# A change to a kernel

A Trainium2 kernel in raw Bass. Each change is traced through the code before it is run; then its result is given, and at the end why.

## The inputs

From the reference program:

~~~python
kernel_name = 'mk_perceiver_d1_seqx_r4_199f71'
~~~

The reference program's inputs, by name, type and shape:

~~~text
x: float32 [32, 64, 512]
ctx_2048: float32 [32, 256, 512]
mask_BxS2_bk0: bool [32, 256]
L0_attn_wq_a_w: float32 [384, 512]
L0_attn_wq_a_b: float32 [384]
L0_attn_q_norm_w: float32 [384]
L0_attn_wq_b_w: float32 [3072, 384]
L0_attn_wq_b_b: float32 [3072]
L0_attn_wkv_a_w: float32 [192, 512]
L0_attn_wkv_a_b: float32 [192]
L0_attn_kv_norm_w: float32 [128]
L0_attn_wkv_b_w: float32 [4096, 128]
L0_attn_wo_w: float32 [512, 2048]
L0_attn_wo_b: float32 [512]
L0_ffn_gate_w: float32 [512, 8]
L0_ffn_up_w: float32 [512, 2048]
L0_ffn_down_w: float32 [2048, 512]
L0_ffn_expert_weight: float32 [512, 512]
L0_ffn_ln_gamma: float32 [512]
L0_ffn_ln_beta: float32 [512]
~~~

## The kernel

This version passes the check below. Parts that the changes do not touch are left out, as marked.

~~~python
from contextlib import ExitStack
import concourse.bass as bass
from concourse import mybir
F32 = mybir.dt.float32
F32R = mybir.dt.float32r
BF16 = mybir.dt.bfloat16
U8 = mybir.dt.uint8
U16 = mybir.dt.uint16
ALU = mybir.AluOpType
ACT = mybir.ActivationFunctionType
AX_X = mybir.AxisListType.X
P = 128
BATCH, SEQ, HID, CTX = 32, 64, 512, 256
TOK = BATCH * SEQ
PAIRS = TOK // P
KH = HID // P
HEADS, QLR, KVLR, NOPE, ROPE, VD = 16, 384, 128, 128, 64, 128
KQ = QLR // P
# ... lines 19 to 27 left out
BIG = 1e30
def mm3(nc, out, lhs, rhs, first=True, last=True):
    (lh, ll), (rh, rl) = lhs, rhs
    nc.tensor.matmul(out, lh, rl, start=first, stop=False)
    nc.tensor.matmul(out, ll, rh, start=False, stop=False)
    return nc.tensor.matmul(out, lh, rh, start=False, stop=last)
def bcast_rows(ap, rows=P):
    return ap.rearrange("(a d) -> a d", a=1).broadcast_to([rows, ap.shape[0]])
# ... lines 36 to 40 left out
BYTES = {F32: 4, F32R: 4, BF16: 2, U8: 1, U16: 2}
def room(shape, dt=F32):
    n = BYTES[dt]
    for d in shape[1:]:
        n *= d
    return -(-n // 32) * 32
class Area:
    def __init__(self, nc, stage, at, end):
        self.nc, self.stage, self.at, self.end = nc, stage, at, end
    def __call__(self, name, shape, dt=F32):
        t = self.nc.alloc_sbuf_tensor_at(self.stage + "_" + name, shape, dt, offset=self.at)
        self.at += room(shape, dt)
        assert self.at <= self.end, (name, self.at, self.end)
        return t
    def pair(self, name, shape):
        return self(name + "_hi", shape, F32R), self(name + "_lo", shape, F32R)
WQ_COLS = HEADS * QKD
RAW_A, RAW_B = 2 * HEADS * P + KQ * WQ_COLS + 6 * HID, 10 * HID
OVER_X = 10
class Memory:
    def __init__(self, nc):
        def at(name, shape, offset, dt=F32):
            return nc.alloc_sbuf_tensor_at("m_" + name, shape, dt, offset=offset)
        low = -(-nc.sbuf_base // 64) * 64
        base, top = low + 7168, 229344
        self.low = Area(nc, "m", low, base)
        end = top - 1792
        kept = Area(nc, "m", end, top)
        self.vec_rows, self.vec_cols = kept("vec_rows", [VECTORS + HP, P]), kept("vec_cols", [P, VECTORS])
        self.ident = kept("ident", [P, P])
# ... lines 71 to 76 stand in the diff
        self.raw = at("raw", [P, RAW_A + RAW_B], base)
        self.keys_raw = self.raw[:, 0:HEADS * P].rearrange("p (h c) -> p h c", h=HEADS)
        self.values_raw = self.raw[:, HEADS * P:2 * HEADS * P].rearrange("p (h c) -> p h c", h=HEADS)
        self.wq_raw = self.raw[:, 2 * HEADS * P:2 * HEADS * P + KQ * WQ_COLS].rearrange("p (k n) -> p k n", k=KQ)
        self.out_raw = self.raw[:, 2 * HEADS * P + KQ * WQ_COLS:].rearrange("p (h n) -> p h n", h=HEADS)
        unit = [P, 6 * HEADS // 4 * 32]
        self.sc, self.pT_hi = at("sc", unit, base), at("pT_hi", unit, base, F32R)
        self.pT, self.pT_lo = at("pT", unit, base + room(unit)), at("pT_lo", unit, base + room(unit), F32R)
        self.by_sin1 = at("by_sin1", [P, 4 * P], base + 2 * room(unit))
        assert 2 * room(unit) + room([P, 4 * P]) <= half
        self.oT_hi = at("oT_hi", [P, HEADS // 4, 4 * P], base + half, F32R)
        self.wq_lo = at("wq_lo", [P, KQ, WQ_COLS], base + 2 * half, F32R)
        self.wvo_lo = at("wvo_lo", [P, HEADS, HID], base + 2 * half + wq, F32R)
        tail = base + 2 * half + wq + wvo
        self.x_tiles = tail - OVER_X * tile
        ctx = tail + (PAIRS - OVER_X) * tile
        self.loads = Area(nc, "m", tail, ctx)
        self.contexts = Area(nc, "x", ctx, ctx + 8 * KH * tile)
        self.rest = Area(nc, "x", ctx + 8 * KH * tile, end)
        self.wq_hi = at("wq_hi", [P, KQ, WQ_COLS], ctx, F32R)
        self.wvo_hi = at("wvo_hi", [P, HEADS, HID], ctx + wq, F32R)
        a = ctx + wq + wvo
        self.after = (a, end)
# ... lines 100 to 103 left out
        self.up = weight("up", [P, KH, INTER], ctx, base + 2 * half)
        self.down = weight("down", [P, KI, HID], ctx + wq, base + 2 * half + wq)
        up = room([P, KH, INTER])
        quad, part, z_in = 4 * tile, KH // 2 * room([P, 4 * P]), room([P, 4, ZW + ROPE])
        self.x2 = [over("x2_0", [P, 4, HID], tail), over("x2_1", [P, 4, HID], a)]
        self.xn = over("xn", [P, HID], tail + z_in)
        ex = room([P, KH, NEXP + HID])
        ex_at = a + quad
        self.ex = weight("ex", [P, KH, NEXP + HID], ex_at, ex_at + ex)
        self.h = over("h", [P, 2, 512], low)
        start, slots = ex_at + 2 * ex, 6 * tile
        self.hT = ([over(f"hT_hi{n}", [P, 4 * P], start + n * tile, F32R) for n in range(6)],
                   [over(f"hT_lo{n}", [P, 4 * P], base + n * tile, F32R) for n in range(6)])
        self.y = [over("y0", [P, HID], tail + quad), over("y1", [P, HID], base + slots),
                  over("y2", [P, HID], low + 2 * tile), over("y3", [P, HID], base + slots + tile)]
        self.gamma = over("gamma", [P, HID], start + slots)
        self.beta = over("beta", [P, HID], start + slots + tile)
        xnT_hi = over("xnT_hi", [P, KH, 4 * P], start + slots + 2 * tile, F32R)
        assert start + slots + 2 * tile + quad <= end
        at_lo = base + 2 * half + up
        xnT_lo = over("xnT_lo", [P, 2, (ctx + up - at_lo) // 4], at_lo, F32R)
        self.xnT = (xnT_hi, xnT_lo[:, :, 0:part // 4].rearrange("p a (k n) -> p a k n", k=KH // 2))
        free = Area(nc, "f", low + 3 * tile + 5 * room([P, 6 * HEADS // 4]), base)
        self.stats, self.mv = ([free(f"{name}{n}", [P, 4, width]) for n in range(2)] for name, width in (("stats", 6), ("mv", 2)))
        self.ve, self.rstd = ([free(f"{name}{n}", [P, 4]) for n in range(2)] for name in ("ve", "rstd"))
        self.top, self.scale = free("top", [P, 4, 8]), free("scale", [P, 4])
class Banks:
    def __init__(self, nc, ctx):
        (self.turn0, self.free, self.score, self.prob, self.turn1, self.read, self.z0, self.z1) = (
            ctx.enter_context(nc.psum_tensor("b_" + n, [P, 512], F32))
            for n in "turn0 free score prob turn1 read z0 z1".split())
        self.ring = [self.turn0, self.free, self.score, self.prob]
def stage_x(nc, ctx, A, scratch, mem, banks, w):
    sb, pair = mem.rest, mem.rest.pair
    x_all = nc.alloc_sbuf_tensor_at("x_x_all", [P, PAIRS, HID], F32, offset=mem.x_tiles)
    RING = 4
    ctxT = mem.contexts("ctxT", [P, RING, KH, 2 * CTX])
    ctx_in = mem.contexts("ctx_in", [P, RING, KH, HID])
    ident = mem.ident
# ... lines 143 to 150 stand in the diff
    pT = sb("pT", [P, CTX // P, P])
    xn1 = sb("xn1", [P, HID])
    xnT1 = [pair("xnT1a", [P, KH, P]), pair("xnT1b", [P, KH, P])]
    zbuf = sb("zbuf", [P, 2, ZB])
    zblk = zbuf[:, :, 0:ZB - KVLR].rearrange("p a (r k j) -> p a r k j", r=QUADS, k=ZBLK - 1)
    zb = sb("zb", [P, 2, ZW])
    neg_half = mem.neg_half
    junk = sb("junk", [P, QLR])
    rope_tmp = sb("rope_tmp", [P, 2, ROPE])
    small = sb("small", [P, 2 * ROPE + ZW + KVLR])
    cos, sin = small[:, 0:ROPE], small[:, ROPE:2 * ROPE]
    qkv_b, kv_w = small[:, 2 * ROPE:2 * ROPE + ZW], small[:, 2 * ROPE + ZW:]
    stats = [sb("stats0", [P, 6]), sb("stats1", [P, 6])]
    mean_var = [sb("mean_var0", [P, 2]), sb("mean_var1", [P, 2])]
    var_eps = [sb("var_eps0", [P, 1]), sb("var_eps1", [P, 1])]
    rstd = [sb("rstd0", [P, 1]), sb("rstd1", [P, 1])]
    shift = [sb("shift0", [P, 1]), sb("shift1", [P, 1])]
    negmax = sb("negmax", [P, 1])
    esum = sb("esum", [P, 1])
    rinv = sb("rinv", [P, 1])
    rvalid = sb("rvalid", [P, 1])
    ssq = sb("ssq", [P, 2])
    q_var = sb("q_var", [P, 2])
    q_rstd = sb("q_rstd", [P, 2])
    b_turn0, b_turn1, b_score, b_prob, b_read = banks.turn0, banks.turn1, banks.score, banks.prob, banks.read
    b_z = [banks.z0, banks.z1]
# ... lines 177 to 190 stand in the diff
    def has(p):
        return 0 <= p < PAIRS
    def slots(slot):
        for p in range(PAIRS):
            slot(p, p % 2)
    def write_z(eng, p, par):
        eng.wait_ge(s["z_kv"], p + 1)
        eng.wait_ge(s["z_rope"], p + 1)
        eng.wait_ge(s["q_scaled"], p + 1)
        eng.dma_start(z_t[p], zbuf[:, par]).then_inc(s[f"z_stored{par}"], 16)
    def sync(sp):
        def load_x(p):
            if p >= XR:
                sp.wait_ge(s[f"x_loaded{p % XR}"], 16 * (p // XR))
            sp.dma_start(x_all[:, p], x_t[p]).then_inc(s[f"x_loaded{p % XR}"], 16)
        def load_ctxT(p):
            if p >= RING:
                sp.wait_ge(s["scored"], p - RING + 1)
            sp.dma_start(ctxT[:, p % RING], A["ctx_turned"][p]).then_inc(s[f"ctxT_loaded{p % RING}"], 16)
        def load_ctx(p):
            if p >= RING:
                sp.wait_ge(s["read"], p - RING + 1)
            sp.dma_start(ctx_in[:, p % RING], A["ctx_rows"][p]).then_inc(s[f"ctx_loaded{p % RING}"], 16)
        def store_z(p, par):
            write_z(sp, p, par)
        def store_x1(first, n, done):
            sp.wait_ge(s["x1_done"], first + n)
            sp.dma_start(x1_t[first:first + n].rearrange("t p d -> p t d"), x_all[:, first:first + n]).then_inc(s[done], 16)
        def slot(p, par):
            if has(p + 6):
                load_x(p + 6)
            if has(p + 4):
                load_ctxT(p + 4)
            if has(p + 3):
                load_ctx(p + 3)
            if p == 2:
                w.load_vectors(sp)
            if p == 10:
                w.load_keys(sp)
            for c in range(w.QUERY_LOADS):
                if p == QUERIES_AT[c]:
                    w.load_queries(sp, c)
            if p == PAIRS - 3:
                store_x1(0, OVER_X, "x1_first")
            if p == PAIRS - 2:
                w.load_values(sp)
            if p == PAIRS - 1:
                sp.wait_ge(s["x1_first"], 16)
                w.load_last(sp)
# ... lines 240 to 252 stand in the diff
        load_x(3)
        load_ctxT(2)
        load_ctx(1)
        load_x(4)
        sp.dma_start(w_raw[:], A["w_latent"].rearrange("(k p) n -> p k n", p=P)).then_inc(s["w_loaded"], 16)
# ... lines 258 to 263 stand in the diff
    def gpsimd(pool):
        g = nc.gpsimd
        held = pool.alloc_register("x_pool_held")
        g.memset(ident[:], 0.0).then_inc(s["pool_setup"], 1)
        g.memset(neg_half[:], -0.5).then_inc(s["consts"], 1)
        g.memset(mem.eps[:], 1e-5).then_inc(s["consts"], 1)
# ... lines 270 to 276 stand in the diff
            pool.wait_ge(s[f"eps{k}"], p + 1)
            g.tensor_tensor(rstd[k][:], var_eps[k][:], neg_half[:, 0:1], ALU.pow).then_inc(s[f"rstd{k}"], 1)
            n = count(pool, held, p + 1)
            pool.wait_ge(s["consts"], 3)
            pool.wait_ge(s[f"rstd{k}"], n)
            g.tensor_scalar(shift[k][:], mean_var[k][:, 0:1], rstd[k][:], -1.0, ALU.mult, ALU.mult).then_inc(s[f"shift{k}"], 1)
        def latent_rstd(p):
            pool.wait_ge(s["q_scaled"], p)
            pool.wait_ge(s["z_kv"], p)
            pool.wait_ge(s["q_var"], 2 * (p + 1))
            g.tensor_tensor(q_rstd[:], q_var[:], neg_half[:, 0:2], ALU.pow).then_inc(s["q_rstd"], 1)
        def rotate(p, par):
            k, h = zb[:, par, QLR + KVLR:ZW], ROPE // 2
            pool.wait_ge(s["small_loaded"], 16)
            pool.wait_ge(s["z_rope"], p)
            pool.wait_ge(s["z_biased"], 2 * (p + 1))
            g.tensor_tensor(rope_tmp[:, 0, :], k, cos, ALU.mult).then_inc(s["z_parts"], 1)
            g.tensor_tensor(rope_tmp[:, 1, 0:h], k[:, h:ROPE], sin[:, 0:h], ALU.mult).then_inc(s["z_parts"], 1)
            g.tensor_tensor(rope_tmp[:, 1, h:ROPE], k[:, 0:h], sin[:, h:ROPE], ALU.mult).then_inc(s["z_parts"], 1)
            pool.wait_ge(s[f"z_stored{par}"], 8 * (p - par))
            pool.wait_ge(s["z_parts"], 3 * (p + 1))
            twice = [rope_tmp[:, n, :].rearrange("p (q j) -> p q j", j=BLK).unsqueeze(1).broadcast_to([P, 2, 2, BLK]) for n in range(2)]
            g.tensor_tensor(zblk[:, par, :, KQ].rearrange("p (d q) j -> p d q j", d=2), twice[0], twice[1],
                            ALU.add).then_inc(s["z_rope"], 1)
        def slot(p, par):
            if has(p + 2):
                rstd_of(0, p + 2)
            if has(p - 4):
                latent_rstd(p - 4)
# ... lines 306 to 316 stand in the diff
        a = nc.scalar
        flat = "p k n -> p (k n)"
        def norm(k, p, dst, src):
            act.wait_ge(s[f"shift{k}"], p + 1)
            act.wait_ge(s[f"turned{k}"], p)
            a.activation(dst[:], src, ACT.Identity, scale=rstd[k][:], bias=shift[k][:]).then_inc(s[f"norm{k}"], 1)
        def turned0(p):
            act.wait_ge(s["turned0"], p + 1)
            act.wait_ge(s["scored"], p)
            a.copy(xnT0[:].rearrange(flat), b_turn0[:]).then_inc(s["xT0"], 1)
        def turned1_hi(p, par):
            act.wait_ge(s["turned1"], p + 1)
            if not isinstance(p, int) or p >= 2:
                act.wait_ge(s["z_made"], 2 * (p - 1))
            a.copy(xnT1[par][0][:].rearrange(flat), b_turn1[:]).then_inc(s["xT1_hi"], 1)
        def exp(p):
# ... lines 333 to 339 stand in the diff
            a.copy(pT[:].rearrange(flat), b_prob[:, 0:CTX]).then_inc(s["pT"], 1)
        def squares(p, par):
            act.wait_ge(s["z_biased"], 2 * (p + 1))
            act.wait_ge(s["q_var"], 2 * p)
            a.activation(junk[:], zb[:, par, 0:QLR], ACT.Square, accum_out=ssq[:, 0:1]).then_inc(s["squared"], 1)
            act.wait_ge(s["squared"], 2 * p + 1)
            a.activation(junk[:, 0:KVLR], zb[:, par, QLR:QLR + KVLR], ACT.Square, accum_out=ssq[:, 1:2]).then_inc(s["squared"], 1)
        def scale_q(p, par):
            act.wait_ge(s["q_rstd"], p + 1)
            act.wait_ge(s[f"z_stored{par}"], 8 * (p - par))
            a.activation(zblk[:, par, :, 0:KQ], zb[:, par, 0:QLR].rearrange("p (k r j) -> p r k j", k=KQ, r=QUADS), ACT.Copy,
                         scale=q_rstd[:, 0:1]).then_inc(s["q_scaled"], 1)
        def slot(p, par):
            if has(p - 1):
                turned_probs(p - 1)
            if has(p + 1):
                norm(0, p + 1, xn0, x_all[:, p + 1])
            if has(p - 4):
                squares(p - 4, par)
            exp(p)
            if has(p - 4):
                scale_q(p - 4, par)
            if has(p - 2):
                turned1_hi(p - 2, par)
            if has(p + 1):
                turned0(p + 1)
            if has(p - 1):
                norm(1, p - 1, xn1, x_all[:, p - 1])
            if has(p - 4):
# ... lines 369 to 374 left out
    def vector(dve):
# ... lines 376 to 380 left out
        def var(k, p, src):
            n = count(dve, held, p + 1)
            v.bn_stats(stats[k][:], src).then_inc(s[f"stats{k}"], 1)
            dve.wait_ge(s["x_loaded0"], 16)
# ... lines 385 to 388 left out
            if k == 0:
                v.tensor_scalar(var_eps[k][:], mean_var[k][:, 1:2], float(HID), HID * 1e-5, ALU.mult, ALU.add).then_inc(s["eps0"], 1)
            else:
                v.tensor_scalar(var_eps[k][:], mean_var[k][:, 1:2], 1e-5, None, ALU.add).then_inc(s["eps1"], 1)
# ... lines 393 to 395 left out
        def latent_var(p):
            dve.wait_ge(s["q_rstd"], p)
            dve.wait_ge(s["squared"], 2 * (p + 1))
            for n, width in enumerate((QLR, KVLR)):
                v.tensor_scalar(q_var[:, n:n + 1], ssq[:, n:n + 1], 1.0 / width, 1e-6, ALU.mult, ALU.add).then_inc(s["q_var"], 1)
        def latent_kv(p, par):
            dve.wait_ge(s["q_rstd"], p + 1)
            dve.wait_ge(s[f"z_stored{par}"], 8 * (p - par))
            v.scalar_tensor_tensor(zbuf[:, par, ZB - KVLR:], zb[:, par, QLR:QLR + KVLR], q_rstd[:, 1:2], kv_w,
                                   ALU.mult, ALU.mult).then_inc(s["z_kv"], 1)
        def turned1_lo(p, par):
            dve.wait_ge(s["xT1_hi"], p + 1)
            if not isinstance(p, int) or p >= 2:
                dve.wait_ge(s["z_made"], 2 * (p - 1))
# ... lines 410 to 417 stand in the diff
            dve.wait_ge(s["inverted"], p + 1)
            dve.wait_ge(s["maxed"], p + 1)
            dve.wait_ge(s["x1_done"], p)
            v.scalar_tensor_tensor(rvalid[:], negmax[:], BIG / 2, rinv[:], ALU.is_lt, ALU.mult).then_inc(s["validated"], 1)
        def residual(p):
            dve.wait_ge(s["read"], p + 1)
            dve.wait_ge(s["validated"], p + 1)
            v.scalar_tensor_tensor(x_all[:, p], b_read[:], rvalid[:], x_all[:, p], ALU.mult, ALU.add).then_inc(s["x1_done"], 1)
            dve.wait_ge(s["x_loaded0"], 16)
            dve.wait_ge(s["x1_done"], p + 1)
            var(1, p, x_all[:, p])
        def bias(p, par):
            for n in range(2):
                dve.wait_ge(s["small_loaded"], 16)
# ... lines 432 to 437 left out
                v.tensor_tensor(zb[:, par, cols], b_z[n][:, 0:ZH], qkv_b[:, cols], ALU.add).then_inc(s["z_biased"], 1)
        def slot(p, par):
            maximum(p)
            if has(p + 2):
                first_var(p + 2)
            if has(p - 4):
                latent_var(p - 4)
            if has(p - 1):
                residual(p - 1)
            if has(p - 2):
                turned1_lo(p - 2, par)
            validate(p)
            if has(p - 4):
                latent_kv(p - 4, par)
            if has(p - 3):
                bias(p - 3, 1 - par)
            if p == PAIRS - 3:
                w.columns(dve)
            if p == 2:
                dve.wait_ge(s["w_hi"], 1)
# ... lines 458 to 465 stand in the diff
    def tensor(pe):
        t = nc.tensor
        def turn(dst, src, n=KH):
            for k in range(n):
                last = t.transpose(dst[:, P * k:P * k + P], src[:, P * k:P * k + P], ident[:])
            return last
        def turn0(p):
            pe.wait_ge(s["norm0"], p + 1)
            pe.wait_ge(s["xT0"], p)
            turn(b_turn0, xn0).then_inc(s["turned0"], 1)
        def turn1(p):
            pe.wait_ge(s["norm1"], p + 1)
            pe.wait_ge(s["xT1_lo"], p)
            turn(b_turn1, xn1).then_inc(s["turned1"], 1)
        def project(p, par):
            (xnT1_hi, xnT1_lo) = xnT1[par]
            pe.wait_ge(s["xT1_lo"], p + 1)
            if isinstance(p, int) and p == 0:
                pe.wait_ge(s["w_lo"], 1)
            for n in range(2):
                pe.wait_ge(s["z_biased"], 2 * p)
                cols = slice(ZH * n, ZH * n + ZH)
                for k in range(KH):
                    mm = mm3(nc, b_z[n][:, 0:ZH], (xnT1_hi[:, k], xnT1_lo[:, k]), (w_hi[:, k, cols], w_lo[:, k, cols]),
                             k == 0, k == KH - 1)
# ... lines 491 to 509 stand in the diff
            pe.wait_ge(s[f"ctx_loaded{p % RING}"], 16 * (p // RING + 1))
            pe.wait_ge(s["x1_done"], p)
            chunks = CTX // P
            for c in range(chunks):
                for b in range(2):
                    rows = slice(SEQ * b, SEQ * b + SEQ)
                    mm = t.matmul(b_read[rows], pT[:, c, rows], ctx_in[:, p % RING, chunks * b + c],
                                  start=c == 0, stop=c == chunks - 1)
            mm.then_inc(s["read"], 1)
        def slot(p, par):
            score(p)
            if has(p - 1):
                read(p - 1)
            if p >= PAIRS - 2:
                w.fill_bias(pe, HEADS // 2 * (p - PAIRS + 2), HEADS // 2 * (p - PAIRS + 3))
            if has(p - 2):
                turn1(p - 2)
            if has(p + 1):
                turn0(p + 1)
            if has(p - 3):
                project(p - 3, 1 - par)
            pe.wait_ge(s["exped"], p + 1)
            pe.wait_ge(s["pT"], p)
            turn(b_prob, probs, CTX // P).then_inc(s["p_turned"], 1)
            if p == PAIRS - 3:
                w.turn_vectors(pe)
        pe.wait_ge(s["consts"], 3)
# ... lines 537 to 542 left out
    def over(eng):
        for par in range(2):
            eng.wait_ge(s[f"z_stored{par}"], 8 * PAIRS)
    return dict(sync=sync, gpsimd=gpsimd, scalar=scalar, vector=vector, tensor=tensor,
                tiles_stored=tiles_stored, over=over, s=s)
def stage_m(nc, ctx, A, scratch, mem, banks, w, x):
    NP_COLS = HEADS * NOPE
    T4 = 4
    TT = T4 * P
    GROUPS = PAIRS // T4
    HU = 4
    UNITS = HEADS // HU
    PE_COLS = HU * ROPE
    QB = SEQ // 2
    BLOCKS = 6 * HU
    PARTS = P // QB
    assert PARTS == QUADS and QB == BLK
    def sem_set(names):
        return {n: ctx.enter_context(nc.semaphore("m_" + n)) for n in names.split()}
    wq_hi, wq_lo, wvo_hi, wvo_lo = mem.wq_hi, mem.wq_lo, mem.wvo_hi, mem.wvo_lo
    q_bias, rope_bias, ident, causal = mem.q_bias, mem.rope_bias, mem.ident, mem.causal
    load, low, sb = mem.loads, mem.low, Area(nc, "m", *mem.after)
    z_in = load("z_in", [P, PARTS * T4, ZBLK, BLK])
    wo_b = load("wo_b", [P, HID])
    by_sin, swapped = [low("by_sin", [P, TT]), mem.by_sin1], low("swapped", [P, TT])
    cos, sin = low("cos", [P, 2 * P]), low("sin", [P, 2 * P])
    tops, mx, adds, es, rs = (low(n, [P, 2, 3, HU]) for n in "tops mx adds es rs".split())
    x1 = sb("x1", [P, T4, HID])
    oT_lo = sb("oT_lo", [P, HU, TT], F32R)
    kv_hi, kv_lo = sb.pair("kv", [P, T4, KVLR])
    keys_all = sb("keys", [P, 2, T4, PARTS, QB])
    qT = sb("qT", [P, HU, TT])
    qpe = sb("qpe", [P, HU // 2, TT])
    zT_hi = sb("zT_hi", [P, KQ, TT], F32R)
    zT = nc.alloc_sbuf_tensor_at("m_zT", [P, KQ, TT], F32, offset=sb.at)
    zT_lo = sb("zT_lo", [P, KQ, TT], F32R)
    kv_raw = sb("kv_raw", [P, T4, KVLR])
# ... lines 580 to 602 left out
    s = sem_set("x1_loaded x1_biased tables x2_stored setup consts "
                "zq_turned zq_hi zq_lo k_turned0 k_turned1 kv_hi kv_lo rope_made by_sin swapped by_cos "
                "qpe_done q_made q_done scored s_turned masked maxed topped shifted exped added totalled inverted normed p_turned "
# ... lines 606 to 626 left out
    def sync(sp):
        def load_tables():
            sp.dma_start(cos[:], A["rope_cos_turned"]).then_inc(s["tables"], 16)
            sp.dma_start(sin[:], A["rope_sin_turned"]).then_inc(s["tables"], 16)
            sp.dma_start(wo_b[:], bcast_rows(A["L0_attn_wo_b"])).then_inc(s["tables"], 16)
# ... lines 632 to 671 left out
    def gpsimd(pool):
# ... lines 673 to 675 left out
        for c in range(PARTS):
            rows = causal[part(c)].rearrange("p (h k) -> p h k", k=QB)
            q.affine_select(out=rows, in_=rows, compare_op=ALU.is_ge, fill=-BIG, base=0,
                            pattern=[[0, HU], [-1, QB]], channel_multiplier=1).then_inc(s["consts"], 1)
        pool.wait_ge(s["consts"], PARTS)
        def rope_add(u, m):
            pool.wait_ge(s["by_cos"], 2 * u + m + 1)
            pool.wait_ge(s["swapped"], 64 * (2 * u + m + 1))
            q.tensor_tensor(qpe[:, m], qpe[:, m], swapped[:], ALU.add).then_inc(s["qpe_done"], 1)
        def bias_x1(g):
            pool.wait_ge(s["x1_loaded"], 16 * PARTS * (g + 1))
            for j in range(T4):
                q.tensor_tensor(x1[:, j], x1[:, j], wo_b[:], ALU.add).then_inc(s["x1_biased"], 1)
        def mask(u):
            pool.wait_ge(s["s_turned"], 2 * (u + 1))
            own = sc[:].rearrange("p (b w n) -> p b w n", b=2, w=3)[:, :, 0::2]
            q.tensor_tensor(own, own, causal[:].unsqueeze(1).unsqueeze(1).broadcast_to([P, 2, 2, HU * QB]),
                            ALU.add).then_inc(s["masked"], 1)
        def norm(u):
            pool.wait_ge(s["inverted"], u + 1)
            e = sc[:].rearrange("p (n k) -> p n k", k=QB)
            q.tensor_tensor(e, e, rs[:].rearrange("p b w h -> p (b w h)").unsqueeze(2).broadcast_to([P, BLOCKS, QB]),
                            ALU.mult).then_inc(s["normed"], 1)
# ... lines 699 to 711 left out
    def scalar(act):
# ... lines 713 to 722 left out
        def q_part(n, u, h):
            act.wait_ge(s["q_made"], 4 * u + h + 1)
            act.wait_ge(s["scored"], u)
            a.activation(qT[:, h], b_q[h % 2][:], ACT.Identity,
                         bias=q_bias[:, HU * n + h:HU * n + h + 1]).then_inc(s["q_done"], 1)
        def probs(u):
# ... lines 729 to 736 left out
        def exp(u):
            act.wait_ge(s["shifted"], u + 1)
            a.activation(sc[:], sc[:], ACT.Exp, scale=SCALE).then_inc(s["exped"], 1)
        def slot(g, n, u, values_hi):
# ... lines 741 to 748 left out
            if runs(g, n, 1):
                probs(u - 1)
# ... lines 751 to 760 left out
        return dict(latent=latent, exp=exp,
                    groups=lambda values_hi: slots(act, lambda g, n, u: slot(g, n, u, values_hi)), q_part=q_part,
                    probs=probs, out=out)
    def vector(dve):
# ... lines 765 to 782 left out
        def rotate(n, u, m):
            def times(table, dst, done):
                v.scalar_tensor_tensor(dst.rearrange("p (b q) -> p b q", b=2),
                                       b_r[m][:].rearrange("p (b q) -> p b q", b=2),
                                       rope_bias[:, HU // 2 * n + m:HU // 2 * n + m + 1],
                                       table[:].unsqueeze(1).broadcast_to([P, 2, 2 * P]), ALU.add, ALU.mult).then_inc(s[done], 1)
# ... lines 789 to 794 left out
        def probs(u):
# ... lines 796 to 812 left out
        def over_keys(u, own, both, op, done, behind):
            v.tensor_reduce(both[:].rearrange("p b w h -> p (b w h)"), sc[:].rearrange("p (n k) -> p n k", k=QB), AX_X, op).then_inc(s[done], 1)
            dve.wait_ge(s[done], u + 1)
            v.tensor_copy(own[:, :, 0], both[:, :, 0]).then_inc(s[behind], 1)
            v.tensor_tensor(own[:, :, 1:3], both[:, :, 1].unsqueeze(2).broadcast_to([P, 2, 2, HU]),
                            both[:, :, 2].unsqueeze(2).broadcast_to([P, 2, 2, HU]), op).then_inc(s[behind], 1)
        def shift(u):
            dve.wait_ge(s["masked"], u + 1)
            over_keys(u, mx, tops, ALU.max, "maxed", "topped")
            dve.wait_ge(s["topped"], 2 * (u + 1))
            rows = sc[:].rearrange("p (n k) -> p n k", k=QB)
            v.tensor_tensor(rows, rows, mx[:].rearrange("p b w h -> p (b w h)").unsqueeze(2).broadcast_to([P, BLOCKS, QB]),
                            ALU.subtract).then_inc(s["shifted"], 1)
        def invert(u):
            dve.wait_ge(s["exped"], u + 1)
            dve.wait_ge(s["normed"], u)
            over_keys(u, es, adds, ALU.add, "added", "totalled")
            dve.wait_ge(s["totalled"], 2 * (u + 1))
            v.reciprocal(rs[:], es[:]).then_inc(s["inverted"], 1)
        def residual(g, u, i):
# ... lines 833 to 836 left out
            v.tensor_tensor(x1[:, i], b_w[i % 2][:], x1[:, i], ALU.add).then_inc(s["x2_done"], 1)
        def slot(g, n, u, values_lo, first_var):
            head = isinstance(u, int)
            def add(i):
# ... lines 841 to 850 left out
            if runs(g, n, 1):
                turn_probs(u - 1)
                probs(u - 1)
            add(0)
# ... lines 855 to 859 left out
            add(1)
# ... lines 861 to 866 left out
            add(2)
            if n == 3 and has_next(g):
                latent(g + 1, 2)
            add(3)
# ... lines 871 to 885 left out
        def tables():
            dve.wait_ge(s["tables"], 48)
            dve.wait_ge(s["consts"], PARTS)
        return dict(turn_latent=turn_latent, latent=latent, turn_keys=turn_keys, groups=groups, rotate=rotate, invert=invert, probs=probs, out=out,
                    turn_scores=turn_scores, turn_probs=turn_probs, shift=shift, residual=residual, tables=tables)
    def tensor(pe):
        t_ = nc.tensor
        def rope_half(g, n, u, m):
# ... lines 894 to 899 left out
            first = NP_COLS + PE_COLS * n + P * m
            cols = slice(first, first + P)
# ... lines 902 to 942 left out
        def scores(g, u):
# ... lines 944 to 959 left out
            for b in range(2):
                for k in range(2):
                    for h in range(2):
                        for c in range(PARTS):
                            of = slice(SEQ * h, SEQ * h + SEQ)
# ... lines 965 to 999 left out
class Weights:
    R = 4
# ... lines 1002 to 1007 left out
    def __init__(self, nc, ctx, A, mem, banks):
        self.nc, self.A, self.mem, self.banks = nc, A, mem, banks
# ... lines 1010 to 1018 left out
    def key_cols(self, f):
        first = f // self.KQ_FILLS * self.R * NOPE
        return slice(first, first + self.R * NOPE)
# ... lines 1022 to 1024 left out
    KQ_FILLS = KQ
    def load_vectors(self, sp):
        sp.dma_start(self.vec_rows[:], self.A["vectors"]).then_inc(self.s["vec_loaded"], 16)
    def load_raw(self, sp, first, n, done):
        sp.dma_start(self.mem.raw[:, first:first + n], self.A["attn_raw"][:, first:first + n]).then_inc(self.s[done], 16)
# ... lines 1030 to 1044 left out
    def fill_bias(self, pe, first, behind):
        pe.wait_ge(self.s["keys_loaded"], 16)
        pe.wait_ge(self.s["cols"], 2)
        for j in range(first, behind):
            mm = self.nc.tensor.matmul(self.banks.free[:, j:j + 1], self.mem.keys_raw[:, j], self.b_col[:, j:j + 1],
                                       start=True, stop=True)
        if behind == HEADS:
# ... lines 1052 to 1056 left out
    def tensor(self, pe):
        t, s, mem = self.nc.tensor, self.s, self.mem
        def fill_keys(f):
# ... lines 1060 to 1066 left out
            k, first = f % KQ, f // KQ * self.R
            for j in range(self.R):
                mm = t.matmul(self.bank(f)[:, NOPE * j:NOPE * j + NOPE],
                              mem.wq_raw[:, k, NOPE * (first + j):NOPE * (first + j) + NOPE],
                              mem.keys_raw[:, first + j], start=True, stop=True)
# ... lines 1072 to 1080 left out
        a, s, mem = self.nc.scalar, self.s, self.mem
# ... lines 1082 to 1090 left out
    def vector(self, dve):
        v, s, mem = self.nc.vector, self.s, self.mem
        def keys_lo(f):
            dve.wait_ge(s["hi"], f + 1)
            k, cols = f % KQ, self.key_cols(f)
            v.scalar_tensor_tensor(mem.wq_lo[:, k, cols], self.bank(f)[:], self.q_norm[:, k:k + 1], mem.wq_hi[:, k, cols].bitcast(F32),
                                   ALU.mult, ALU.subtract).then_inc(s["lo"], 1)
        def bias():
# ... lines 1099 to 1104 left out
        return dict(keys_lo=keys_lo, bias=bias, values_lo=values_lo)
    def gpsimd(self, pool):
        g, s, mem = self.nc.gpsimd, self.s, self.mem
        def rope_scaled(n):
# ... lines 1109 to 1111 left out
            g.tensor_tensor(raw, raw, self.q_norm.unsqueeze(2).broadcast_to([P, KQ, HEADS * ROPE // self.ROPE_ROUNDS]),
                            ALU.mult).then_inc(s["rope"], 1)
# ... lines 1114 to 1121 left out
def stage_f(nc, ctx, A, scratch, out, mem, banks, m):
    T4 = 4
    TT = T4 * P
    GROUPS = PAIRS // T4
# ... lines 1126 to 1130 left out
    def sem_set(names):
        return {n: ctx.enter_context(nc.semaphore("f_" + n)) for n in names.split()}
# ... lines 1133 to 1151 left out
    s = sem_set("x2_loaded0 x2_loaded1 small out_stored0 out_stored1 stats0 var0 eps0 rstd0 norm0 "
                "stats1 var1 eps1 rstd1 scaled1 turned xT_hi xT_lo up relu squared h_hi h_lo "
                "w_hi w_lo expert top sum2 weighted down summed x2_beta out_done")
# ... lines 1155 to 1158 left out
    up_t = A["L0_ffn_up_w"].rearrange("(k p) (c n) -> c p k n", p=P, c=UP_CHUNKS)
    down_t = A["L0_ffn_down_w"].rearrange("(c k p) n -> c p k n", p=P, k=PART)
    gate_t = A["L0_ffn_gate_w"].rearrange("(k p) n -> p k n", p=P)
    ex_t = A["L0_ffn_expert_weight"].rearrange("(k p) n -> p k n", p=P)
# ... lines 1163 to 1175 left out
    FLIGHT = 3
    w_loaded = [ctx.enter_context(nc.semaphore(f"f_w_loaded{n}")) for n in range(FLIGHT)]
    loaded_after = [16 * sum(len(chunks[d][3]) for d in range(c % FLIGHT, c + 1, FLIGHT)) for c in range(CHUNKS)]
    def sync(sp):
        def load_x2(g):
            sp.dma_start(x2[g % 2][:], x2_t[g]).then_inc(s[f"x2_loaded{g % 2}"], 16)
        def load_weights(c):
# ... lines 1183 to 1186 left out
            if c >= FLIGHT:
                sp.wait_ge(w_loaded[c % FLIGHT], loaded_after[c - FLIGHT])
            for dst, src in chunks[c][3]:
                sp.dma_start(dst, src).then_inc(w_loaded[c % FLIGHT], 16)
        def load_small():
            sp.dma_start(gamma[:], bcast_rows(A["L0_ffn_ln_gamma"])).then_inc(s["small"], 16)
            sp.dma_start(beta[:], bcast_rows(A["L0_ffn_ln_beta"])).then_inc(s["small"], 16)
# ... lines 1194 to 1209 left out
    def gpsimd(pool):
        q = nc.gpsimd
        def rsqrt(k, g):
            pool.wait_ge(s[f"var{k}"], T4 * (g + 1))
            q.tensor_tensor(ve[k][:], mv[k][:, :, 1], eps[:], ALU.add).then_inc(s[f"eps{k}"], 1)
            pool.wait_ge(s[f"eps{k}"], g + 1)
            q.tensor_tensor(rstd[k][:], ve[k][:], neg_half[:], ALU.pow).then_inc(s[f"rstd{k}"], 1)
        def rsqrt_last(j):
            pool.wait_ge(s["var1"], T4 * LAST + j + 1)
            q.tensor_tensor(ve[1][:, j:j + 1], mv[1][:, j, 1:2], eps[:, 0:1], ALU.add).then_inc(s["eps1"], 1)
# ... lines 1220 to 1229 left out
        def add_beta(g, j):
            pool.wait_ge(s["small"], 32)
            pool.wait_ge(s["norm0"], T4 * (g + 1))
            q.tensor_tensor(x2[g % 2][:, j], x2[g % 2][:, j], beta[:], ALU.add).then_inc(s["x2_beta"], 1)
# ... lines 1234 to 1249 left out
    def scalar(act):
        a = nc.scalar
        def round_weights(c):
# ... lines 1253 to 1255 left out
            act.wait_ge(w_loaded[c % FLIGHT], loaded_after[c])
            a.copy(hi, raw).then_inc(s["w_hi"], 1)
        def turned(g, j):
# ... lines 1259 to 1262 left out
            a.copy(xnT_hi[:, :, P * j:P * j + P], bank_t(g, j)[:].rearrange("p (k n) -> p k n", k=KH)).then_inc(s["xT_hi"], 1)
# ... lines 1264 to 1296 left out
    def vector(dve):
# ... lines 1298 to 1305 left out
        def norm0(g, j):
# ... lines 1307 to 1309 left out
            v.tensor_scalar(xn[:], x2[g % 2][:, j], mv[0][:, j, 0:1], rstd[0][:, j:j + 1],
                            ALU.subtract, ALU.mult).then_inc(s["norm0"], 1)
        def split_weights(c):
            dve.wait_ge(s["w_hi"], c + 1)
            hi, raw, lo, _ = chunks[c]
            v.tensor_tensor(lo, raw, hi.bitcast(F32), ALU.subtract).then_inc(s["w_lo"], 1)
        def turned(g, j):
            dve.wait_ge(s["xT_hi"], T4 * g + j + 1)
            tok = slice(P * j, P * j + P)
            v.tensor_tensor(xnT_lo[:, :, :, tok], bank_t(g, j)[:].rearrange("p (a k n) -> p a k n", a=2, k=KH // 2),
                            xnT_hi[:, :, tok].bitcast(F32).rearrange("p (a k) n -> p a k n", a=2), ALU.subtract).then_inc(s["xT_lo"], 1)
        def square(g, c):
            k = KI * g + c
            dve.wait_ge(s["relu"], k + 1)
            v.tensor_tensor(h[:, k % 2], h[:, k % 2], h[:, k % 2], ALU.mult).then_inc(s["squared"], 1)
        def gate(g, j):
# ... lines 1326 to 1330 left out
            v.tensor_tensor(scale[:, j:j + 1], top[:, j, 0:1], top[:, j, 1:2], ALU.add).then_inc(s["sum2"], 1)
        def add_down(g, j):
            dve.wait_ge(s["down"], STEPS * g + STEPS - T4 + j + 1)
            dve.wait_ge(s["weighted"], 2 * (T4 * g + j + 1))
            v.tensor_tensor(y[j][:], b_d[j][:], y[j][:], ALU.add).then_inc(s["summed"], 1)
# ... lines 1336 to 1339 left out
        def scale_gamma(g, j):
            dve.wait_ge(s["small"], 32)
            dve.wait_ge(s["var1"], T4 * g + j + 1)
            v.scalar_tensor_tensor(y[j][:], y[j][:], mv[1][:, j, 0:1], gamma[:], ALU.subtract, ALU.mult).then_inc(s["scaled1"], 1)
        def finish(g, j):
# ... lines 1345 to 1347 left out
            v.scalar_tensor_tensor(x2[g % 2][:, j], y[j][:], rstd[1][:, j:j + 1], x2[g % 2][:, j],
                                   ALU.mult, ALU.add).then_inc(s["out_done"], 1)
# ... lines 1350 to 1381 left out
    def tensor(pe):
        t = nc.tensor
        def turn(g, j):
# ... lines 1385 to 1389 left out
            for k in range(KH):
                last = t.transpose(bank_t(g, j)[:, P * k:P * k + P], xn[:, P * k:P * k + P], ident[:])
            last.then_inc(s["turned"], 1)
        def up(g, c):
# ... lines 1394 to 1396 left out
            if g == 0 and c % 2 == 0:
                pe.wait_ge(s["w_lo"], AT[f"up{c // 2}"] + 1)
# ... lines 1399 to 1401 left out
            for n in range(KH):
                mm = mm3(nc, bank_u(k)[:], (up_hi[:, n, cols], up_lo[:, n, cols]),
                         (xnT_hi[:, n], xnT_lo[:, n // 2, n % 2]), n == 0, n == KH - 1)
            mm.then_inc(s["up"], 1)
        def expert(g, j):
            if g == 0 and j == 0:
                pe.wait_ge(s["w_lo"], AT["ex"] + 1)
# ... lines 1409 to 1411 left out
            for k in range(KH):
                mm3(nc, b_e[:, 0:NEXP + HALF], (xnT_hi[:, k, cols], xnT_lo[:, k // 2, k % 2, cols]),
                    (ex_hi[:, k, 0:NEXP + HALF], ex_lo[:, k, 0:NEXP + HALF]), k == 0, k == KH - 1)
            for k in range(KH):
                mm = mm3(nc, b_g[:, 0:HALF], (xnT_hi[:, k, cols], xnT_lo[:, k // 2, k % 2, cols]),
                         (ex_hi[:, k, NEXP + HALF:], ex_lo[:, k, NEXP + HALF:]), k == 0, k == KH - 1)
# ... lines 1418 to 1423 left out
        def down_step(g, c):
            if g == 0 and c % PART == 0:
                pe.wait_ge(s["w_lo"], AT[f"down{c // PART}"] + 1)
# ... lines 1427 to 1440 left out
        def tail(g):
            if g == 0:
                pe.wait_ge(s["w_lo"], AT["down3"] + 1)
# ... lines 1444 to 1458 left out
def program(nc, A, scratch, out):
    with ExitStack() as ctx:
        mem, banks = Memory(nc), Banks(nc, ctx)
        weights = Weights(nc, ctx, A, mem, banks)
        X = stage_x(nc, ctx, A, scratch, mem, banks, weights)
        M = stage_m(nc, ctx, A, scratch, mem, banks, weights, X)
        F = stage_f(nc, ctx, A, scratch, out, mem, banks, M)
        L = PAIRS - 1
        G, U = PAIRS // 4 - 1, HEADS * PAIRS // 16 - 1
# ... lines 1468 to 1525 left out
        def _(act):
# ... lines 1527 to 1566 left out
            m["probs"](U - 1)
# ... lines 1568 to 1576 left out
            m["probs"](U)
# ... lines 1578 to 1591 left out
        def _(dve):
# ... lines 1593 to 1596 left out
            x["bias"](L - 2, L % 2)
            w["bias"]()
# ... lines 1599 to 1601 left out
            x["bias"](L - 1, 1 - L % 2)
# ... lines 1603 to 1610 left out
            x["bias"](L, L % 2)
# ... lines 1612 to 1635 left out
            dve.wait_ge(M["s"]["x1_biased"], PAIRS)
# ... lines 1637 to 1646 left out
            m["probs"](U - 1)
# ... lines 1648 to 1665 left out
            m["probs"](U)
# ... lines 1667 to 1683 left out
        def _(pe):
# ... lines 1685 to 1701 left out
            pe.wait_ge(X["s"]["z_biased"], 2 * PAIRS)
# ... lines 1703 to 1734 left out
                m["project"](3, U, i)
            for c in range(3, 16):
                f["chunk"](0, c)
            f["tail"](0)
            f["groups"]()
_INS = ["x", "mask_BxS2_bk0", "L0_attn_wo_b", "L0_ffn_gate_w", "L0_ffn_up_w", "L0_ffn_down_w", "L0_ffn_expert_weight", "L0_ffn_ln_gamma",
        "L0_ffn_ln_beta"]
def rope_tables():
    import numpy as np
    inv = (1.0 / np.float32(10000.0) ** (np.arange(0, ROPE, 2, dtype=np.float32) / np.float32(ROPE))).astype(np.float32)
    f = np.arange(SEQ, dtype=np.float32)[:, None] * inv[None, :]
    cos, sin = np.cos(f).astype(np.float32), np.sin(f).astype(np.float32)
    return np.concatenate([cos, cos], 1), np.concatenate([-sin, sin], 1)
def rope_tables_turned():
# ... lines 1749 to 1760 stand in the diff
    q_b = np.asarray(inputs["L0_attn_wq_b_w"]).reshape(HEADS, QKD, QLR)
    kv_b = np.asarray(inputs["L0_attn_wkv_b_w"]).reshape(HEADS, 2, NOPE, KVLR)
    wo = np.asarray(inputs["L0_attn_wo_w"])
    q_bias = np.asarray(inputs["L0_attn_wq_b_b"]).reshape(HEADS, QKD)
    rows = np.concatenate([inputs["L0_attn_wq_a_b"], inputs["L0_attn_wkv_a_b"], inputs["L0_attn_kv_norm_w"]])
    return {
        "small": np.concatenate([np.concatenate([np.concatenate(rope_tables(), 1)] * 2, 0), np.tile(rows, (P, 1))], 1),
        "vectors": np.concatenate([q_bias[:, 0:NOPE], np.asarray(inputs["L0_attn_q_norm_w"]).reshape(KQ, P),
                                   q_bias[:, NOPE:].reshape(HP, P)], 0),
        "ctx_rows": ctx.reshape(PAIRS, 2, 2, P, HID).transpose(0, 3, 1, 2, 4).reshape(PAIRS, P, KH, HID),
        "ctx_turned": ctx.reshape(PAIRS, 2, CTX, KH, P).transpose(0, 4, 3, 1, 2).reshape(PAIRS, P, KH, 2 * CTX),
        "w_latent": np.concatenate([inputs["L0_attn_wq_a_w"], inputs["L0_attn_wkv_a_w"]], 0).T,
        "attn_raw": np.concatenate([
            kv_b.transpose(2, 1, 0, 3).reshape(P, 2 * HEADS * KVLR),
            np.concatenate([q_b[:, 0:NOPE].transpose(1, 2, 0).reshape(NOPE, KQ, P, HEADS).transpose(0, 1, 3, 2).reshape(P, KQ, HEADS * P),
                            q_b[:, NOPE:].reshape(HEADS * ROPE, KQ, P).transpose(2, 1, 0)], 2).reshape(P, KQ * WQ_COLS),
            wo.reshape(HID, HEADS, VD).transpose(2, 1, 0).reshape(P, HEADS * HID)], 1),
    }
def kernel(**inputs):
    import numpy as np
    import concourse.bacc as bacc
    from concourse.bass_utils import run_bass_kernel_spmd
# ... lines 1783 to 1789 stand in the diff
    out = nc.dram_tensor("out_dram", (BATCH, SEQ, HID), F32, kind="ExternalOutput").ap()
    scratch = {n: nc.dram_tensor(n + "_scratch", shape, F32, kind="Internal").ap()
               for n, shape in (("x1", (TOK, HID)), ("z", (TOK, ZB)), ("x2", (TOK, HID)))}
    program(nc, A, scratch, out)
    r = run_bass_kernel_spmd(nc, [{n + "_dram": a for n, a in arrays.items()}], core_ids=[0])
    return r.results[0]["out_dram"]
~~~

## The check

Each version is built for the chip and then run in the instruction-level simulator with its race detector on. The run must end, and the outputs must be finite and agree with the reference within bounds. A version can fail by a data race, a semaphore race, a deadlock, NaN or inf, wrong values, a read of memory that it has not written, or a refusal by the build. The simulator fills memory that was never written with NaN and refuses most reads of bytes that still belong to an earlier tile.

## Change 1, to the kernel above

~~~diff
--- before.py
+++ after.py
@@ -71,6 +71,9 @@
         self.causal = kept("causal", [P, HEADS // 4 * 32])
         self.q_bias, self.rope_bias = kept("q_bias", [P, HEADS]), kept("rope_bias", [P, HP])
         self.neg_half, self.eps = kept("neg_half", [P, 4]), kept("eps", [P, 4])
+        self.masks = at("masks", [P, PAIRS, CTX], low, U8)
+        self.mask_bias = at("mask_bias", [P, 2, CTX], low + room([P, PAIRS, CTX], U8))
+        assert room([P, PAIRS, CTX], U8) + room([P, 2, CTX]) <= base - low
         tile = room([P, HID])
         half = room([P, HEADS * P])
         wq, wvo = room([P, KQ, WQ_COLS]), room([P, HEADS, HID])
@@ -143,8 +146,7 @@
     w_hi = sb("w_hi", [P, KH, ZW], F32R)
     w_raw = nc.alloc_sbuf_tensor_at("x_w_raw", [P, KH, ZW], F32, offset=sb.at)
     w_lo = sb("w_lo", [P, KH, ZW], F32R)
-    mask_u8 = sb("mask_u8", [BATCH, CTX], U8)
-    picks = sb("picks", [P, PAIRS + CTX // P, P], U16)
+    masked = sb("masked", [P, CTX])
     xn0 = sb("xn0", [P, HID])
     xnT0 = sb("xnT0", [P, KH, P])
     probs = sb("probs", [P, CTX])
@@ -177,14 +179,13 @@
     s = {n: ctx.enter_context(nc.semaphore("x_" + n)) for n in (
         "x_loaded0 x_loaded1 x_loaded2 x_loaded3 x_loaded4 x_loaded5 masks_loaded small_loaded w_loaded ctxT_first0 ctxT_first1 "
         "ctxT_loaded0 ctxT_loaded1 ctxT_loaded2 ctxT_loaded3 ctx_loaded0 ctx_loaded1 ctx_loaded2 ctx_loaded3 x1_first x1_rest "
-        "z_stored0 z_stored1 pool_setup consts masks_built w_hi w_lo "
+        "z_stored0 z_stored1 pool_setup consts mask_biased masked w_hi w_lo "
         "stats0 var0 eps0 rstd0 shift0 norm0 turned0 xT0 stats1 var1 eps1 rstd1 shift1 norm1 turned1 xT1_hi xT1_lo "
         "scored maxed exped inverted validated p_turned pT "
         "read x1_done z_made z_biased squared q_var q_rstd q_scaled z_parts z_kv z_rope").split()}
     x_t = A["x"].rearrange("(t b) s d -> t (b s) d", b=2)
     x1_t = scratch["x1"].rearrange("(t p) d -> t p d", p=P)
     z_t = scratch["z"].rearrange("(t p) d -> t p d", p=P)
-    mask_rows = picks[:, PAIRS:].bitcast(BF16).rearrange("p a n -> p (a n)")
     XR = 6
     QUERIES_AT = (11, 12, 12, 13, 13, 13)
     ZH = ZW // 2
@@ -240,13 +241,16 @@
                 store_x1(OVER_X, PAIRS - 1 - OVER_X, "x1_rest")
         def first_ctxT(h):
             sp.dma_start(ctxT[:, 0, 2 * h:2 * h + 2], A["ctx_turned"][0, :, 2 * h:2 * h + 2]).then_inc(s[f"ctxT_first{h}"], 16)
+        def load_masks(first, behind):
+            rows = A["mask_BxS2_bk0"].rearrange("(p b) n -> b p n", b=2)
+            for b in range(2):
+                sp.dma_start(mem.masks[SEQ * b:SEQ * b + SEQ, first:behind],
+                             rows[b:b + 1, first:behind].broadcast_to([SEQ, behind - first, CTX])).then_inc(s["masks_loaded"], 16)
         load_x(0)
         first_ctxT(0)
         load_x(1)
         first_ctxT(1)
-        sp.dma_start(mask_u8[:], A["mask_BxS2_bk0"]).then_inc(s["masks_loaded"], 16)
-        sp.wait_ge(s["pool_setup"], 2)
-        sp.dma_start(picks[0:BATCH, 0:PAIRS].rearrange("p a n -> p (a n)"), A["picks"]).then_inc(s["masks_loaded"], 16)
+        load_masks(0, 2)
         load_x(2)
         load_ctxT(1)
         load_ctx(0)
@@ -258,6 +262,7 @@
         load_ctxT(3)
         load_ctx(2)
         load_x(5)
+        load_masks(2, PAIRS)
         sp.dma_start(small[:], A["small"]).then_inc(s["small_loaded"], 16)
         slots(slot)
         return dict(store_z=store_z, store_x1=store_x1)
@@ -270,7 +275,11 @@
         pool.wait_ge(s["pool_setup"], 1)
         g.affine_select(out=ident[:], in_=ident[:], compare_op=ALU.not_equal, fill=1.0, base=0,
                         pattern=[[-1, P]], channel_multiplier=1).then_inc(s["consts"], 1)
-        g.memset(picks[:].bitcast(F32), 0.0).then_inc(s["pool_setup"], 1)
+        def mask_bias(p):
+            pool.wait_ge(s["masks_loaded"], 32 if p < 2 else 64)
+            if p >= 2:
+                pool.wait_ge(s["masked"], p - 1)
+            g.tensor_scalar(mem.mask_bias[:, p % 2], mem.masks[:, p], BIG, -BIG, ALU.mult, ALU.add).then_inc(s["mask_biased"], 1)
         def rstd_of(k, p):
             pool.wait_ge(s["consts"], 3)
             pool.wait_ge(s[f"norm{k}"], p)
@@ -306,11 +315,15 @@
                 rotate(p - 4, par)
             if has(p - 1):
                 rstd_of(1, p - 1)
+            if has(p + 1) and p:
+                mask_bias(p + 1)
             if p == 2:
                 pool.wait_ge(s["w_loaded"], 16)
                 g.tensor_copy(w_hi[:], w_raw[:]).then_inc(s["w_hi"], 1)
         rstd_of(0, 0)
+        mask_bias(0)
         rstd_of(0, 1)
+        mask_bias(1)
         slots(slot)
         return dict(latent_rstd=latent_rstd, rstd_of=rstd_of, rotate=rotate)
     def scalar(act):
@@ -333,7 +346,7 @@
             act.wait_ge(s["maxed"], p + 1)
             act.wait_ge(s["p_turned"], p)
             act.wait_ge(s["validated"], p)
-            a.activation(probs[:], b_score[:, 0:CTX], ACT.Exp, bias=negmax[:], accum_out=esum[:]).then_inc(s["exped"], 1)
+            a.activation(probs[:], masked[:], ACT.Exp, bias=negmax[:], accum_out=esum[:]).then_inc(s["exped"], 1)
         def turned_probs(p):
             act.wait_ge(s["p_turned"], p + 1)
             act.wait_ge(s["read"], p)
@@ -410,8 +423,12 @@
             split(xnT1[par][1][:].rearrange(flat), b_turn1[:], xnT1[par][0][:].rearrange(flat), s["xT1_lo"])
         def maximum(p):
             dve.wait_ge(s["scored"], p + 1)
+            dve.wait_ge(s["mask_biased"], p + 1)
+            dve.wait_ge(s["exped"], p)
+            v.tensor_tensor(masked[:], b_score[:, 0:CTX], mem.mask_bias[:, p % 2], ALU.add).then_inc(s["masked"], 1)
             dve.wait_ge(s["validated"], p)
-            v.tensor_reduce(negmax[:], b_score[:, 0:CTX], AX_X, ALU.max, negate=True).then_inc(s["maxed"], 1)
+            dve.wait_ge(s["masked"], p + 1)
+            v.tensor_reduce(negmax[:], masked[:], AX_X, ALU.max, negate=True).then_inc(s["maxed"], 1)
         def validate(p):
             dve.wait_ge(s["exped"], p + 1)
             v.reciprocal(rinv[:], esum[:]).then_inc(s["inverted"], 1)
@@ -458,8 +475,6 @@
                 split(w_lo[:].rearrange(flat), w_raw[:].rearrange(flat), w_hi[:].rearrange(flat), s["w_lo"])
         first_var(0)
         first_var(1)
-        dve.wait_ge(s["masks_loaded"], 32)
-        v.tensor_scalar(mask_rows[0:BATCH], mask_u8[:], BIG, -BIG, ALU.mult, ALU.add).then_inc(s["masks_built"], 1)
         slots(slot)
         return dict(turned1_lo=turned1_lo, latent_var=latent_var, residual=residual,
                     latent_kv=latent_kv, bias=bias)
@@ -491,19 +506,16 @@
                 mm.then_inc(s["z_made"], 1)
         def score(p):
             pe.wait_ge(s["xT0"], p + 1)
-            pe.wait_ge(s["exped"], p)
+            pe.wait_ge(s["masked"], p)
             if p:
                 pe.wait_ge(s[f"ctxT_loaded{p % RING}"], 16 * (p // RING + (1 if p % RING else 0)))
-            if p == 0:
-                pe.wait_ge(s["masks_built"], 1)
-            t.matmul(b_score[:, 0:CTX], picks[:, p].bitcast(BF16), mask_rows, start=True, stop=False)
             for k in range(KH):
                 if p == 0 and k % 2 == 0:
                     pe.wait_ge(s[f"ctxT_first{k // 2}"], 16)
                 for b in range(2):
                     rows = slice(SEQ * b, SEQ * b + SEQ)
                     mm = t.matmul(b_score[rows, 0:CTX], xnT0[:, k, rows], ctxT[:, p % RING, k, CTX * b:CTX * b + CTX],
-                                  start=False, stop=k == KH - 1)
+                                  start=k == 0, stop=k == KH - 1)
             mm.then_inc(s["scored"], 1)
         def read(p):
             pe.wait_ge(s["pT"], p + 1)
@@ -1749,12 +1761,6 @@
     import numpy as np
     cos, sin = rope_tables()
     return (np.tile(np.concatenate([t, t], 1).T.reshape(P, 2, 1, SEQ // 2), (1, 1, 4, 1)).reshape(P, 2 * P) for t in (cos, -sin))
-def picks():
-    import numpy as np
-    one = 0x3F80
-    rows = np.zeros((BATCH, TOK), np.uint16)
-    rows[np.arange(TOK) // SEQ, np.arange(TOK)] = one
-    return rows
 def laid_out(inputs):
     import numpy as np
     ctx = np.asarray(inputs["ctx_2048"])
@@ -1783,7 +1789,6 @@
     nc = bacc.Bacc("TRN2", target_bir_lowering=False, num_devices=1, dynamic_dma_scratch_size=1024)
     arrays = {name: np.ascontiguousarray(inputs[name]) for name in _INS}
     arrays.update((name, np.ascontiguousarray(a)) for name, a in laid_out(inputs).items())
-    arrays["picks"] = picks()
     arrays["rope_cos_turned"], arrays["rope_sin_turned"] = rope_tables_turned()
     A = {n: nc.dram_tensor(n + "_dram", a.shape, mybir.dt.from_np(a.dtype), kind="ExternalInput").ap()
          for n, a in arrays.items()}
~~~

### Trace

1. The diff, hunk by hunk.
 - Memory: `masks` U8 at `low`, `mask_bias` F32 after it, plus an assert.
 - stage_x tiles: `mask_u8` and `picks` go, `masked` [P, 256] comes.
 - Semaphores: `masks_built` goes, `mask_biased` and `masked` come; the `mask_rows` view goes.
 - SP: `load_masks`, called for (0, 2) early and (2, PAIRS) after `load_x(5)`, replaces the mask and picks DMAs and the `pool_setup` wait.
 - Pool: the picks memset goes; `mask_bias(p)` comes and is called for 0 and 1 before the slots, then p+1 in slot p.
 - ACT: exp reads `masked`, not `b_score`.
 - DVE: `maximum` adds the bias into `masked` and reduces that; the `mask_rows` build goes.
 - PE: the mask matmul goes, its successors start with `k == 0`, and the wait on `exped` becomes one on `masked`.
 - Host: `picks` goes.

2. Space. PAIRS = 2048/128 = 16. `masks` takes 16*256 = 4096 bytes and `mask_bias` 2*256*4 = 2048. The sum is 6144, and `base - low` is 7168, so the assert holds. In `rest`, `mask_u8` took 256 bytes, `picks` (16+2)*128*2 = 4608; `masked` takes 1024. That area shrinks.

3. Do the new bytes at `low` have other users? stage_m's Area starts there: `by_sin` 0..2048, `swapped` 2048..4096, `cos` 4096..5120, `sin` 5120..6144. So `load_tables` writes exactly over `mask_bias`. Where `load_tables` is called, and after which waits, is in lines left out. The printed lines decide nothing here; it stays an open risk.

4. Mask layout. `"(p b) n -> b p n"` makes row 2p+b pair p, half b. `rows[b:b+1, first:behind]` is [1, n, 256], broadcast to 64 partitions 64b..64b+63, which matches `(t b) s d -> t (b s) d`. Every partition and pair of `masks` gets written by the two calls: 0..1 and 2..15. The source may repeat. No dtype cast takes place, so SP is a legal issuer.

5. Bias values. `g.tensor_scalar(..., BIG, -BIG, ALU.mult, ALU.add)` reads SBUF U8 and writes SBUF F32, legal on Pool. Mask 1 gives 0, mask 0 gives -1e30. A fully masked row gives negmax = 1e30, exp of about 0, and `validate` zeroes it through `is_lt` BIG/2. All finite.

6. PE. In `score(p)` each half b writes `b_score[rows, 0:CTX]`, with start at k = 0. Does the second half's start clear the first half's bits? The Trainium skill on PSUM says the clear covers the bank over only the 32-partition quadrants written: half 0 is quadrants 0-1, half 1 is 2-3. They are separate, so each accumulates its four matmuls properly. Next write into the bank: `score(p)` waits `masked` >= p, and the add of p-1 is now the bank's only reader. Closed.

7. DVE and ACT around `masked`. For p = 1: the add waits `scored` 2, `mask_biased` 2, `exped` 1, so exp(0) has read `masked`. The reduce waits `masked` 2 and `validated` 1. exp(1) waits `maxed` 2, which follows the reduce. RAW and WAR are both covered. At p = 0 the waits at 0 pass at once, and at p = 15 they are 16, 16, 15.

8. `mask_bias` slots. For p = 2 the write to slot 0 waits `masked` >= 1, so the add of p = 0 has read slot 0. At p = 15: `masked` >= 14, the add of 13 has read slot 1. The two slots are covered.

9. Does the Pool order lock up? Slot p runs `mask_bias(p+1)`, which needs `masked` >= p, from DVE slot p-1. DVE slot p needs `mask_biased` p+1, from Pool slot p-1. Before it in Pool slot p-1 stands `rstd_of(1, p-2)`, fed by DVE's residual(p-2) in its slot p-1. Each need points to an earlier slot or an earlier place in it. At the start, `rstd_of(0, 0)`, `mask_bias(0)`, `rstd_of(0, 1)`, `mask_bias(1)` need only loads and DVE's two first_var calls, which no longer wait for masks. No cycle.

10. The semaphore `masks_loaded`. `load_masks(0, 2)` issues two DMAs of +16, and `load_masks(2, PAIRS)` another two of +16 on the same semaphore. Pool waits `32 if p < 2 else 64`. Is 32 reachable only by the first two? Between the calls SP issues load_x(2), load_ctxT(1), load_ctx(0), load_x(3), load_ctxT(2), load_ctx(1), load_x(4), the w_raw DMA, load_ctxT(3), load_ctx(2), load_x(5). The waits of `load_x` need p >= XR = 6 and those of the ring loads p >= RING = 4; none applies. The DMA of w_raw has no wait. So SP never waits for the first two mask DMAs before issuing the last two.

11. Could completion order save it? The Trainium skill on DMA says completion is not FIFO per issuing engine, and that two DMAs in flight sharing one semaphore can fill a count with the later one's early engine increments, with data still stale. Here, 16 from the b = 0 first DMA plus 16 from parts of the later DMAs can bring 32 while the b = 1 half of pairs 0 and 1 has not landed. Nothing Pool has done before that wait holds back the second call either: SP waits for no Pool semaphore there, since the `pool_setup` wait was removed. The wait at 64 is the full total and sound; the wait at 32 is met by different increments. The rest of the stage avoids this: `ctxT_first0` and `ctxT_first1` are apart, and `load_x(p)` waits for its semaphore's previous increment.

12. Remaining removals. `pool_setup` now counts 1, and the printed wait for it is 1. `consts` still counts 3 from two memsets and the affine_select, as the waits at 3 expect. No printed line still names `picks`, `mask_rows` or `masks_built`.

13. Forecast. Addresses, values, PSUM groups and slot reuse hold, and the overlap with the stage_m tables is undecidable from the printed lines. What remains, on every schedule, is the wait for 32 on `masks_loaded`, which the second pair of DMAs can help to meet. A race detector should report that as a semaphore race at the first mask use; the stale read behind it is its consequence.

Verdict before the run: it fails with a semaphore race (chance of passing: 8 in 100).

### Result

The version failed with a semaphore race.

~~~text
SemaphoreRace: SP (I-193) increments semaphore 118:x_masks_loaded from 32 to 48 and is not ordered after Pool (I-721)'s wait for it >= 32, which can be met by SP (I-180) (incremented it to 16), SP (I-181) (incremented it to 32) and also by SP (I-181) (incremented it to 32) and this update: on hardware the wait may pass after either.
~~~

## Trying a fix

Steps 10 and 11 found it: Pool I-721 waits for 32 on x_masks_loaded, which SP I-180 and I-181 should supply, but I-193 of the second call, unordered, adds 16 too. SP must see 32 before that call; this needs no further semaphore.

~~~diff
--- before.py
+++ after.py
@@ -263,4 +263,5 @@
         load_ctx(2)
         load_x(5)
+        sp.wait_ge(s["masks_loaded"], 32)
         load_masks(2, PAIRS)
         sp.dma_start(small[:], A["small"]).then_inc(s["small_loaded"], 16)
~~~

When SP waits, only the first two mask DMAs can have raised the count, so 32 means both landed, and the later increments follow those that Pool counts. The total stays 64, and the awaited loads need nothing from Pool, so no deadlock arises. Remaining risk: tables over `mask_bias`, or `rest` tiles now 3840 bytes lower under stage_m. SP's last `store_x1` waits on `x1_done` behind the last mask add, which likely covers the tables. Chance of passing: 82 in 100.

The patched version passed the check.

The run confirms that `sp.wait_ge(s["masks_loaded"], 32)` cures the fault in the simulator; the patched version was not run on a chip. All of change 1 is kept. The price is order: SP can issue neither the later mask loads nor the `small` load and slots behind them until the first masks land. The pass also shows no conflict from the moved tiles or tables. The "likely" about the tables rested on left-out lines.

## Why change 1 failed

The deciding rule: an increment that a wait does not count but that can help to meet it is safe only when it is ordered after that wait, or after the increments that the wait counted. The Trainium skill on DMA says that completion is not FIFO per issuing engine.

Before the change `masks_loaded` had two DMAs, and DVE waited for 32, their full total. On a chip, Pool could have read stale bytes of pairs 0 and 1 (not run).

The trace in hindsight. The forecast before the first run was right, and steps 10 and 11 decided it.

Step 13 calls the stale read the race's "consequence"; the message reports possible completion orders, so the stale read itself is not certain.

The patched version settles step 3's open doubt, the stage_m tables over `mask_bias`, as far as the simulator checks it; that step rested on left-out lines. The pass also supports steps 6 to 9 on PSUM starts, slots and order.

Step 5's "exp of about 0" holds only of the argument: in a fully masked row the exponential is about 1, and `validate` still zeroes the result.

Step 9 is wrong in two details. It says that the two `first_var` calls "no longer wait for masks", but they never did: the removed `dve.wait_ge(s["masks_loaded"], 32)` stood after both. Also, `rstd_of(0, 1)` does not need only loads and the two first_var calls, since `pool.wait_ge(s[f"norm{k}"], p)` also makes it wait for ACT's `norm(0, 0)`. That norm needs only `shift0` at 1, from `rstd_of(0, 0)`, besides its data, so the finding of no cycle stands.

To carry over. Where a semaphore also takes increments that a wait does not count, as when a load is split into two calls, check that each of them is ordered after that wait or after the increments that it counts. An issuer wait in between can give that order; a separate semaphore for the first part removes the need for it.
